# Reordering of adjacency-count sets and strip units in the first layer's work lists on the SP and Activation queues

A Trainium2 kernel in raw Bass, reviewed for correctness before it was run.

## The reference

~~~python
import numpy as np
import jax
import jax.numpy as jnp
def _softmax(x, axis=-1):
    return jax.nn.softmax(x, axis=axis)
def _gelu(x):
    return jax.nn.gelu(x, approximate=True)
def _silu(x):
    return jax.nn.silu(x)
def _sigmoid(x):
    return jax.nn.sigmoid(x)
def _layernorm(x, axis=-1, eps=1e-05):
    m = jnp.mean(x, axis=axis, keepdims=True)
    v = jnp.var(x, axis=axis, keepdims=True)
    return (x - m) / jnp.sqrt(v + eps)
def _scatter_add(tgt, idx, src, axis=0):
    return tgt.at[idx].add(src)
def _segment_sum(src, seg, n):
    return jax.ops.segment_sum(src, seg, n)
kernel_name = 'mk_gnn_preln_d1_gnn_r8_af5081'
def setup_inputs(seed: int=0):
    np.random.seed(seed)
    _w = jnp.asarray
    def _rec_inputs():
        import jax
        import jax.numpy as jnp
        _gk = jax.random.key(seed)
        x = -0.000202 + 1 * jax.random.normal(jax.random.fold_in(_gk, 1), (12500, 128), jnp.float32)
        src = jax.random.randint(jax.random.fold_in(_gk, 2), (200000,), 0, 12500, jnp.int32)
        dst = jax.random.randint(jax.random.fold_in(_gk, 3), (200000,), 0, 12500, jnp.int32)
        _o = jnp.argsort(dst, stable=True)
        src = src[_o]
        dst = dst[_o]
        return (x, src, dst)
    x, src, dst = _rec_inputs()
    def _L0_gnn_setup():
        import jax, jax.numpy as jnp
        import numpy as np
        N, E, F, H, L = (6250, 75000, 128, 128, 5)
        key = jax.random.key(seed)
        ks = jax.random.split(key, 16)
        s = 1.0 / np.sqrt(H)
        u = lambda k, shape: jax.random.uniform(k, shape, jnp.float32, -s, s)
        return {'x': jax.random.normal(ks[0], (N, F), jnp.float32), 'edge_index': jax.random.randint(ks[1], (2, E), 0, N, jnp.int64), 'enc_w1': u(ks[2], (H, F)), 'enc_b1': u(ks[3], (H,)), 'enc_w2': u(ks[4], (H, H)), 'enc_b2': u(ks[5], (H,)), 'conv_w': u(ks[6], (L, H, H)), 'gru_wih': u(ks[7], (3 * H, H)), 'gru_whh': u(ks[8], (3 * H, H)), 'gru_bih': u(ks[9], (3 * H,)), 'gru_bhh': u(ks[10], (3 * H,)), 'dec_w1': u(ks[11], (H, H)), 'dec_b1': u(ks[12], (H,)), 'dec_w2': u(ks[13], (F, H)), 'dec_b2': u(ks[14], (F,))}
    _L0_gnn_all = _L0_gnn_setup()
    _L0_gnn_in = {k: v for k, v in _L0_gnn_all.items() if k in ('enc_w1', 'enc_b1', 'enc_w2', 'enc_b2', 'conv_w', 'gru_wih', 'gru_whh', 'gru_bih', 'gru_bhh', 'dec_w1', 'dec_b1', 'dec_w2', 'dec_b2')}
    del _L0_gnn_all
    return {'x': x, 'src': src, 'dst': dst, 'L0_gnn_enc_w1': _L0_gnn_in['enc_w1'], 'L0_gnn_enc_b1': _L0_gnn_in['enc_b1'], 'L0_gnn_enc_w2': _L0_gnn_in['enc_w2'], 'L0_gnn_enc_b2': _L0_gnn_in['enc_b2'], 'L0_gnn_conv_w': _L0_gnn_in['conv_w'], 'L0_gnn_gru_wih': _L0_gnn_in['gru_wih'], 'L0_gnn_gru_whh': _L0_gnn_in['gru_whh'], 'L0_gnn_gru_bih': _L0_gnn_in['gru_bih'], 'L0_gnn_gru_bhh': _L0_gnn_in['gru_bhh'], 'L0_gnn_dec_w1': _L0_gnn_in['dec_w1'], 'L0_gnn_dec_b1': _L0_gnn_in['dec_b1'], 'L0_gnn_dec_w2': _L0_gnn_in['dec_w2'], 'L0_gnn_dec_b2': _L0_gnn_in['dec_b2']}
def reference(x, src, dst, L0_gnn_enc_w1, L0_gnn_enc_b1, L0_gnn_enc_w2, L0_gnn_enc_b2, L0_gnn_conv_w, L0_gnn_gru_wih, L0_gnn_gru_whh, L0_gnn_gru_bih, L0_gnn_gru_bhh, L0_gnn_dec_w1, L0_gnn_dec_b1, L0_gnn_dec_w2, L0_gnn_dec_b2):
    import jax
    import jax.numpy as jnp
    def _L0_gnn_ref(x, edge_index, enc_w1, enc_b1, enc_w2, enc_b2, conv_w, gru_wih, gru_whh, gru_bih, gru_bhh, dec_w1, dec_b1, dec_w2, dec_b2):
        import jax, jax.numpy as jnp
        import numpy as np
        N, E, F, H, L = (6250, 75000, 128, 128, 5)
        src, dst = (edge_index[0], edge_index[1])
        n_nodes = x.shape[0]
        h = jnp.maximum(x @ enc_w1.T + enc_b1, 0.0) @ enc_w2.T + enc_b2
        def step(h, w):
            m = h @ w
            agg = jax.ops.segment_sum(m[src], dst, num_segments=n_nodes)
            gi = agg @ gru_wih.T + gru_bih
            gh = h @ gru_whh.T + gru_bhh
            ir, iz, i_n = jnp.split(gi, 3, axis=1)
            hr, hz, h_n = jnp.split(gh, 3, axis=1)
            r = jax.nn.sigmoid(ir + hr)
            z = jax.nn.sigmoid(iz + hz)
            n = jnp.tanh(i_n + r * h_n)
            return ((1.0 - z) * n + z * h, None)
        h, _ = jax.lax.scan(step, h, conv_w)
        h = jnp.maximum(h, 0.0)
        out = jnp.maximum(h @ dec_w1.T + dec_b1, 0.0) @ dec_w2.T + dec_b2
        return jax.nn.sigmoid(out)
    edge_index = jnp.stack([src, dst])
    h = jnp.maximum(_layernorm(x, axis=-1), 0.0)
    x = x + _L0_gnn_ref(h, edge_index, L0_gnn_enc_w1, L0_gnn_enc_b1, L0_gnn_enc_w2, L0_gnn_enc_b2, L0_gnn_conv_w, L0_gnn_gru_wih, L0_gnn_gru_whh, L0_gnn_gru_bih, L0_gnn_gru_bhh, L0_gnn_dec_w1, L0_gnn_dec_b1, L0_gnn_dec_w2, L0_gnn_dec_b2)
    return x
_drawn_inputs = setup_inputs
def setup_inputs(seed=0):
    import zlib
    import numpy as np
    out = dict(_drawn_inputs(seed))
    spreads = {}
    factors = {'L0_gnn_enc_w1': 3.444,
     'L0_gnn_enc_b1': 5.835,
     'L0_gnn_enc_w2': 3.867,
     'L0_gnn_enc_b2': 9.198,
     'L0_gnn_conv_w': 4.2,
     'L0_gnn_gru_wih': 2.715,
     'L0_gnn_gru_whh': 21.298,
     'L0_gnn_gru_bih': 200.0,
     'L0_gnn_gru_bhh': 200.0,
     'L0_gnn_dec_b1': 8.0,
     'L0_gnn_dec_b2': 4.985}
    for name, (base, spread) in spreads.items():
        noise = np.random.default_rng([zlib.crc32(name.encode()), seed]).standard_normal(out[name].shape)
        drawn = base * np.exp(spread * noise) if base else spread * noise
        out[name] = jnp.asarray(drawn.astype(out[name].dtype))
    for name, factor in factors.items():
        out[name] = (out[name] * factor).astype(out[name].dtype)
    return out
~~~

## The kernel before

This version passed the check below.

Parts that the change does not touch are left out, as marked.

~~~python
from contextlib import ExitStack
import concourse.bass as bass
from concourse import mybir
P = 128
F32 = mybir.dt.float32
F32R = mybir.dt.float32r
BF16 = mybir.dt.bfloat16
FP16 = mybir.dt.float16
U8 = mybir.dt.uint8
U16 = mybir.dt.uint16
I16 = mybir.dt.int16
I32 = mybir.dt.int32
ALU = mybir.AluOpType
ACT = mybir.ActivationFunctionType
AX_X = mybir.AxisListType.X
N_NODES = 12500
N_EDGES = 200000
LAYERS = 5
H = 128
EPS = 1e-5
X_PARTS = 4
CHUNK = 512
J = CHUNK // P
CHUNKS = -(-N_NODES // CHUNK)
LAST = CHUNKS - 1
LAST_J = -(-(N_NODES - LAST * CHUNK) // P)
NODES_PAD = LAST * CHUNK + LAST_J * P
BLOCKS = NODES_PAD // P
TILES = -(-N_EDGES // P)
GT = 8
GROUPS = -(-TILES // GT)
GROUP_NODES = NODES_PAD // GROUPS
TILE_NODES = GROUP_NODES // GT
MARGIN = 64
ROWS = P
WINDOW = GROUP_NODES + 2 * MARGIN
PLACE = 2 * H
OLD = WINDOW - GROUP_NODES
STEPS = CHUNK // GROUP_NODES
ITER_TILES = STEPS * GT
TAIL_GROUPS = GROUPS - LAST * STEPS
SLOTS = 4
TILE_COLS = CHUNKS * ITER_TILES
GROUP_COLS = CHUNKS * STEPS
SUM_COLS = CHUNK + MARGIN
DENSE_CHUNKS = 13
FIRST_DENSE = 10
PIECE = 7
PIECES = BLOCKS // PIECE
UNITS = ((0, 4), (4, 7))
STRIP_UNITS = PIECES * len(UNITS)
RING_UNITS = 2 * len(UNITS)
PORTIONS = PIECES // 2
PORTION = 2 * PIECE
AHEAD, FRONT, LIGHT = 6, 12, 7
FIRST_BUILT, FIRST_STRIP = 6, 9
SUB = 4
SUBS = DENSE_CHUNKS * CHUNK // SUB
SET = 4
SET_PAIRS = SET // 2
PAIR_NODES = 2 * SUB
CHUNK_PAIRS = CHUNK // PAIR_NODES
CHUNK_SETS = CHUNK_PAIRS // SET_PAIRS
ALL_PAIRS = DENSE_CHUNKS * CHUNK_PAIRS
SETS = DENSE_CHUNKS * CHUNK_SETS
EIGHTH = 64
EIGHTHS = CHUNK // EIGHTH
HALF = EIGHTH // 2
EIGHTH_PAIRS = EIGHTH // PAIR_NODES
ALL_EIGHTHS = DENSE_CHUNKS * EIGHTHS
ROW = PIECE * EIGHTH
COUNT_BANKS = 3
G_LAST = 7
HOTS = 2
KEYS = BLOCKS * SUB
KEY_SETS = CHUNK // SUB
GRAIN = 16
WIN_ROWS = N_EDGES // GRAIN + 8
FIRST_COLS = -(-TILE_COLS // P)
KEY_BANKS = -(-2 * DENSE_CHUNKS * P // CHUNK)
def cuts(n, parts):
    return [(n * i + parts - 1) // parts for i in range(parts + 1)]
X_AT = cuts(LAST, X_PARTS)
assert GROUP_NODES * GROUPS == NODES_PAD and GROUPS % SLOTS == 0 and STEPS == 2 * SLOTS and TAIL_GROUPS == SLOTS
assert PLACE + WINDOW + ROWS // 2 <= CHUNK
assert MARGIN <= GROUP_NODES and TILE_NODES * GT == GROUP_NODES and FIRST_DENSE < DENSE_CHUNKS
assert PIECE * PIECES == BLOCKS and PIECES % 2 == 0 and KEYS <= CHUNK and KEYS < 2048
assert LAST % (2 * X_PARTS) == 0 and ALL_EIGHTHS % 2 == 0 and SET == 4
W_FOLD, W_HH, W_ENC1, W_ENC2, W_DEC1, W_DEC2 = 0, 3, 7, 8, 10, 11
W_CONV = (9, 6, 12, 13, 14)
W_BLOCKS = 15
W_LATER = 7
B_ENC1, B_ENC2, B_IH, B_HH, B_DEC1 = 0, 1, 2, 5, 8
B_COLS = 9
R, Z, N = 0, 1, 2
DUMP_ROWS = P
G_STEPS = 11
N_LOADS = 4
N_EDGE_LOADS = 4
N_CONSTS = 14
N_FLAGS = 5
def tiles_of(c, s):
    return min(GT, TILES - (c * STEPS + s) * GT) if isinstance(c, int) else GT
def in_turn(a, b):
    n = len(a) + len(b)
    both = [(len(a) and (2 * i + 1) * n / len(a), True, x) for i, x in enumerate(a)]
    both += [(len(b) and (2 * i + 1) * n / len(b), False, x) for i, x in enumerate(b)]
    return [(first, x) for _, first, x in sorted(both)]
def in_stages(*stages, between=None):
    for number in range(CHUNKS + len(stages) - 1):
        for s in reversed(range(len(stages))):
            chunk = number - s
            if stages[s] and 0 <= chunk <= LAST:
                stages[s](chunk, LAST_J if chunk == LAST else J)
        if between:
            between(number)
def wait(engine, semaphore, value):
    if not isinstance(value, int) or value > 0:
        engine.wait_ge(semaphore, value)
class Stage:
    def __init__(self, layer):
        self.layer = layer
        self.first = layer == 0
        self.dense = FIRST_DENSE if self.first else DENSE_CHUNKS
        self.c0 = self.dense
        self.gathered_chunks = LAST - self.dense
        self.steps = GROUPS - self.dense * STEPS
        self.n_pieces = self.dense * PIECES
        self.end = self.steps - LIGHT
        first, end = (self.c0 - 1, STEPS - 1), (LAST, TAIL_GROUPS - 1)
        self.groups = [divmod(g, STEPS) for g in range(first[0] * STEPS + first[1], end[0] * STEPS + end[1] + 1)]
        self.halves = 2 * (end[0] + 1) - (2 * first[0] + first[1] // SLOTS)
        self.staged = end[0] + 1 - first[0]
        self.moves = LAST - self.c0
        self.old_loads = (CHUNKS, 0) if self.first else (self.dense + 1, self.gathered_chunks)
        earlier = [Stage(n) for n in range(layer)]
        self.v = layer * CHUNKS
        self.group = sum(len(e.groups) for e in earlier) - (first[0] * STEPS + first[1])
        self.half = sum(e.halves for e in earlier) - (2 * first[0] + first[1] // SLOTS)
        self.iteration = sum(e.staged for e in earlier) - first[0]
        self.moved = sum(e.moves for e in earlier)
        self.move0 = self.moved - self.c0
        self.strips = sum(e.dense for e in earlier)
        self.old = [sum(e.old_loads[i] for e in earlier) for i in range(2)]
        self.tiles_before = [sum(tiles_of(c, s) for e in earlier for c, s in e.groups if s % SLOTS == slot) for slot in range(SLOTS)]
        self.spread_gru()
    def sets_to(self, step):
        if step < FIRST_BUILT:
            return -(-CHUNK_SETS * (step + 1) // FIRST_BUILT)
        return min(SETS, CHUNK_SETS - (CHUNK_SETS - SETS) * (step + 1 - FIRST_BUILT) // (self.end - FIRST_BUILT))
    def units_to(self, step):
        all_units = self.dense * STRIP_UNITS
        return max(0, min(all_units, -(-all_units * (step + 1 - FIRST_STRIP) // (self.end - FIRST_STRIP))))
    def widened_to(self, step):
        if step < FIRST_STRIP - 1:
            return 0
        return min(self.dense * STRIP_UNITS, self.units_to(step) + len(UNITS))
    def pieces_to(self, step):
        if step >= self.end:
            return self.n_pieces + (0 if self.layer == LAYERS - 1 else min(AHEAD, step + 1 - self.end))
        if self.first:
            return self.units_to(step) // len(UNITS)
        return FRONT - (FRONT - self.n_pieces) * (step + 1) // self.end
    def pieces_at(self, step):
        before = AHEAD if step < 0 else self.pieces_to(step - 1)
        return [divmod(m, PIECES) for m in range(before, self.pieces_to(step))]
    def strip_end(self, i):
        return next(t for t in range(-1, self.steps) if self.pieces_to(t) >= (i + 1) * PIECES)
    def spread_gru(self):
        ready = [(self.strip_end(i) + 2, i) for i in range(self.dense)]
        ready += [((d + 1) * STEPS + (2 if d < self.gathered_chunks - 1 else 1), self.dense + d) for d in range(self.gathered_chunks)]
        self.gru_at, at = {}, -3
        for step, chunk in sorted(ready) + [(self.steps, LAST)]:
            at = self.gru_at[chunk] = max(step, at + 3)
        self.order = sorted(self.gru_at, key=lambda chunk: self.gru_at[chunk])
        for i in range(self.dense - 1):
            assert self.gru_at[i] + 1 <= self.strip_end(i + 1)
        assert self.gru_at[LAST - 1] + 3 == self.gru_at[LAST] == self.steps
    def active(self, step):
        return [(chunk, step - self.gru_at[chunk] + 1) for chunk in self.order if 1 <= step - self.gru_at[chunk] + 1 <= G_LAST]
    def gathered(self, c, s):
        if not isinstance(c, int):
            at = self.c0 + 1
            return c * (2 * 16 * GT) + (self.gathered(at, s) - at * 2 * 16 * GT)
        slot = s % SLOTS
        return 16 * (self.tiles_before[slot] + sum(tiles_of(*g) for g in self.groups if g <= (c, s) and g[1] % SLOTS == slot))
    def number_of(self, chunk):
        return self.order.index(chunk)
    def late_portion(self):
        return (self.dense * J - 1) // PORTION
    def piece(self, i, p):
        if not self.first and isinstance(i, int) and i == 0:
            late = (Stage(self.layer - 1).late_portion(), PORTIONS - 1)
            order = [portion for portion in range(PORTIONS) if portion not in late] + list(late)
            return 2 * order[p // 2] + p % 2
        return p
    def unit(self, i, p, u):
        return (i + self.strips) * STRIP_UNITS + (p * len(UNITS) + u)
    def pieces_loaded(self, i, p):
        return (i + self.strips) * (16 * PIECES // 2) + 16 * (p // 2 + 1)
    def old_loaded(self, d, kind):
        return d * 16 + 16 * (self.old[kind] + 1)
def gnn(nc, x, src, dst, dst_next, firsts, group_firsts, dst_rows, windows, weights, biases, dec_b2, out):
    table = [nc.dram_tensor(f"table{i}", (NODES_PAD, 2 * H), F32, kind="Internal").ap() for i in range(2)]
    folded = nc.dram_tensor("folded", (LAYERS, P, 3 * H), F32, kind="Internal").ap()
    states = nc.dram_tensor("states", (CHUNKS, P, CHUNK), F32, kind="Internal").ap()
    adjacency = nc.dram_tensor("adjacency", (DENSE_CHUNKS, P, PIECES, EIGHTHS * ROW), U8, kind="Internal").ap()
    keys = nc.dram_tensor("keys", (P, 2 * SUBS), F32, kind="Internal").ap()
    sums = nc.dram_tensor("sums", (NODES_PAD + DUMP_ROWS, H), F32, kind="Internal").ap()
# ... lines 210 to 216 left out
    with ctx:
        def sb(name, shape, dt=F32):
            return ctx.enter_context(nc.sbuf_tensor(name, shape, dt))
        def ps(name):
            return ctx.enter_context(nc.psum_tensor(name, [P, CHUNK], F32))
        def sem(name):
            return ctx.enter_context(nc.semaphore(name))
# ... lines 224 to 258 left out
        room = early_room.enter_context(nc.sbuf_tensor("room", [P, ROOM + HOT_ROOM], F32))
# ... lines 260 to 350 left out
        four_ps = ctx.enter_context(nc.psum_tensor("four_ps", [P, 4 * CHUNK], F32))
# ... lines 352 to 453 left out
        def _(sp):
# ... lines 455 to 460 left out
            def turn(count):
                if not isinstance(count, int):
                    sp.sem_inc(turns[3], 1)
            def store_state(c, j, ready, count):
# ... lines 465 to 498 left out
            def load_old(c, j, buffer, last_use):
                if last_use is not None:
                    sp.wait_ge(gru, 5 * last_use + 3)
                    turn(last_use)
# ... lines 503 to 507 left out
                    load_x(n, c, j)
            def new_table(layer, v, n, c, j):
                if layer < LAYERS - 1:
                    store_table((layer + 1) % 2, v + CHUNKS, c, j)
                else:
                    store_out(n, c, j)
            def store_eighth(e):
                sp.wait_ge(counts_out, (e + 1) * EIGHTH_PAIRS)
                c, q = divmod(e, EIGHTHS)
                sp.dma_start(adjacency[c, :, :, q * ROW:(q + 1) * ROW], eighth_rows[:, e % 2, :, :]).then_inc(counts_stored[e % 2], 16)
            def load_keys(c):
                wait(sp, hot, (c - 1) * CHUNK_SETS)
                sp.dma_start(chunk_keys[c % 2].rearrange("p (i s) -> p i s", i=2),
                             keys.rearrange("p (i c s) -> c p i s", i=2, s=KEY_SETS)[c, :, :, :]).then_inc(keys_loaded[c % 2], 16)
            def load_piece(k, i, p):
                wait(sp, expanded, (i + k.strips) * STRIP_UNITS + (p - 2) * len(UNITS) + len(UNITS))
                if k.first and p == 0:
                    for u in range(2):
                        sp.wait_ge(counts_stored[u], 16 * (i + 1) * EIGHTHS // 2)
                sp.dma_start(raw[:, p % 2, :, :].rearrange("p q e -> p (q e)"), adjacency[i, :, k.piece(i, p), :]).then_inc(raw_loaded[p % 2], 16)
            def load_portion(layer, portion, stored):
                sp.wait_ge(table_stored, 16 * (CHUNKS * layer + stored + 1))
                a = portion * PORTION
                sp.dma_start(parts[:, a:a + PORTION, :, :].rearrange("p k i f -> p k (i f)").bitcast(F32),
                             table[layer % 2][a * P:(a + PORTION) * P, :].rearrange("(k p) f -> p k f", p=P)).then_inc(parts_loaded[portion], 16)
            def last_chunk_of(portion):
                return min(LAST, ((portion + 1) * PORTION - 1) // J)
            def next_portion(k, portion):
                if k.layer < LAYERS - 1:
                    sp.wait_ge(unit_used, (k.strips + k.dense - 1) * STRIP_UNITS + (portion + 1) * 2 * len(UNITS))
                    stored = max(k.number_of(c) for c in range(portion * PORTION // J, last_chunk_of(portion) + 1))
                    load_portion(k.layer + 1, portion, stored)
            def next_portions(k, step):
                late = k.late_portion()
                for portion in range(PORTIONS - 1):
                    used = (k.dense - 1) * PIECES + 2 * portion + 2
                    if portion != late and k.pieces_to(step - 2) < used <= k.pieces_to(step - 1):
                        next_portion(k, portion)
                if step == k.gru_at[k.dense - 1] + 5:
                    next_portion(k, late)
            def first_layer(k):
                following = Stage(1)
                def load_after(i, p):
                    i, p = divmod(i * PIECES + p + 2, PIECES)
                    if i < k.dense:
                        load_piece(k, i, p)
                    else:
                        load_piece(following, i - k.dense, p)
                sp.wait_ge(state_stored, 16 * CHUNKS)
                sp.wait_ge(keys_out, KEY_BANKS)
                sp.dma_start(keys, edge_keys).then_inc(keys_stored, 16)
                load_portion(0, 0, LAST)
                sp.wait_ge(key_cols_there, 1)
                load_old(k.order[0], J, 0, None)
                sp.wait_ge(keys_stored, 16)
                load_keys(0)
                load_keys(1)
                for portion in range(1, PORTIONS):
                    load_portion(0, portion, LAST)
                def states_and_tables(step):
                    for chunk, t in k.active(step):
                        n, j = k.order.index(chunk), LAST_J if chunk == LAST else J
                        if t == 4:
                            if n + 1 < CHUNKS:
                                after = k.order[n + 1]
                                load_old(after, LAST_J if after == LAST else J, 0, n)
                            new_state(0, n, None, chunk, j)
                        if t == 5:
                            new_table(0, n, None, chunk, j)
                def after_unit(n):
                    n += len(UNITS)
                    if n < k.dense * STRIP_UNITS and n % len(UNITS) == len(UNITS) - 1:
                        load_after(*divmod(n // len(UNITS), PIECES))
                def after_set(m):
                    done = (m + 1) * SET_PAIRS
                    if done % EIGHTH_PAIRS == 0:
                        store_eighth(done // EIGHTH_PAIRS - 1)
                    if (m + 1) % CHUNK_SETS == 0 and 2 <= (m + 1) // CHUNK_SETS + 1 < DENSE_CHUNKS:
                        load_keys((m + 1) // CHUNK_SETS + 1)
                for step in range(k.steps):
                    work = in_turn(range(k.units_to(step - 1), k.units_to(step)), range(k.sets_to(step - 1), k.sets_to(step)))
                    if not work:
                        states_and_tables(step)
                    for at, (is_unit, n) in enumerate(work):
                        if at == min(2, len(work) - 1):
                            states_and_tables(step)
                        if is_unit:
                            after_unit(n)
                        else:
                            after_set(n)
                    if step == FIRST_STRIP - 1:
                        load_piece(k, 0, 0)
                        load_piece(k, 0, 1)
                        load_after(0, 0)
                    if step >= k.end:
                        for i, p in k.pieces_at(step):
                            load_after(i, p)
                    if step == k.end + 1:
                        sp.wait_ge(built, ALL_PAIRS)
                        sp.dma_start(w[:, W_DEC1 * H:(W_DEC2 + 1) * H], weights[:, W_DEC1 * H:(W_DEC2 + 1) * H]).then_inc(weights_again, 16)
                    next_portions(k, step)
                for step in range(k.steps, k.steps + G_LAST):
                    states_and_tables(step)
                load_fold(1)
                next_portion(k, PORTIONS - 1)
            def layers(k):
                layer, c0 = k.layer, k.c0
                last_layer = layer == LAYERS - 1
                following = None if last_layer else Stage(layer + 1)
                def load_after(i, p):
                    i, p = divmod(i * PIECES + p + 2, PIECES)
                    if i < DENSE_CHUNKS:
                        load_piece(k, i, p)
                    elif following:
                        load_piece(following, i - DENSE_CHUNKS, p)
                def states_and_tables(step):
                    for chunk, t in k.active(step):
                        v, n, j = k.v + k.order.index(chunk), k.order.index(chunk), LAST_J if chunk == LAST else J
                        if t == 4:
                            new_state(layer, v, n, chunk, j)
                            if chunk < DENSE_CHUNKS - 1:
                                load_old(chunk + 1, J, 0, v)
                            if chunk == DENSE_CHUNKS - 1:
                                load_old(LAST, LAST_J, 0, v)
                            if DENSE_CHUNKS <= chunk < LAST - 1:
                                load_old(chunk + 1, J, 1, v)
                        if t == (7 if last_layer else 5):
                            new_table(layer, v, n, chunk, j)
                load_old(0, J, 0, k.v - 1)
                for i, p in k.pieces_at(-1):
                    load_after(i, p)
                for step in range(k.steps + G_LAST):
                    if step < k.steps:
                        for i, p in k.pieces_at(step):
                            load_after(i, p)
                    if step == 1:
                        load_old(c0, J, 1, k.v - 1)
                    states_and_tables(step)
                    next_portions(k, step)
                if not last_layer:
                    load_fold(layer + 1)
                next_portion(k, PORTIONS - 1)
            def general():
                def one_chunk(layer, c, j):
                    v = c + layer * CHUNKS
                    wait(sp, gru, 5 * (v - 1) + 3)
                    sp.sem_inc(turns[3], 1)
                    wait(sp, g_turned, v)
                    sp.dma_start(h_old[0][:, 0:j * P], states[c, :, 0:j * P]).then_inc(h_loaded[0], 16)
                    sp.dma_start(by_tile(sum_rows, j), chunk_rows(sums[0:NODES_PAD, :], c, j)).then_inc(g_rows, 16)
                    new_state(layer, v, c, c, j)
                    new_table(layer, v, c, c, j)
                for layer in range(LAYERS):
                    sp.wait_ge(state_stored, 16 * CHUNKS * (layer + 1))
                    sp.wait_ge(g_zeros, layer + 1)
                    sp.dma_start(sums.rearrange("(p r) f -> p (r f)", p=P), zeros).then_inc(g_cleared, 16)
                    sp.wait_ge(g_scattered[layer], 16 * TILES)
                    one_chunk(layer, 0, J)
                    with sp.Fori(1, LAST) as c:
                        one_chunk(layer, c, J)
                    one_chunk(layer, LAST, LAST_J)
# ... lines 669 to 748 left out
        def _(act):
# ... lines 750 to 808 left out
            def make_table(v, j, rows=table_ps):
                act.wait_ge(table_sum, v + (CHUNKS + 1))
                act.wait_ge(table_stored, 16 * (v + CHUNKS))
                nc.scalar.activation(by_half[:, 0:j, 0, :], by_tile(rows, j), ACT.Copy).then_inc(table_hi, 1)
            def relu_state(v, n, j):
                act.wait_ge(gru, 5 * v + 5)
                wait(act, dec1_done, n)
                nc.scalar.activation(relu_h[:, 0:j * P], h_new[:, 0:j * P], ACT.Relu).then_inc(relu_ready, 1)
            def relu_first(n, j):
                act.wait_ge(dec1_done, n + 1)
                wait(act, dec2_done, n)
                nc.scalar.activation(decT[:, 0:j * P], table_ps[:, 0:j * P], ACT.Relu, bias=b[:, B_DEC1:B_DEC1 + 1]).then_inc(decT_ready, 1)
            def sigmoid_out(n, j):
                act.wait_ge(dec_biased, n + 1)
                nc.scalar.activation(out_stage[:, 0:j * P], out_stage[:, 0:j * P], ACT.Sigmoid).then_inc(dec_sig, 1)
            def count_edges(q):
                eighth, j = divmod(q, EIGHTH_PAIRS)
                if j == 0:
                    wait(act, counts_stored[eighth % 2], 16 * (eighth // 2))
                act.wait_ge(built, q + 1)
                nc.scalar.activation(eighth_counts[:, eighth % 2, :, j * SUB:(j + 1) * SUB],
                                     count_banks[q % COUNT_BANKS][:, 0:KEYS].rearrange("p (k d) -> p k d", d=SUB), ACT.Copy).then_inc(counts_out, 1)
            def expand_unit(k, i, p, u):
                a, e = UNITS[u]
                unit = k.unit(i, p, u)
                act.wait_ge(raw_loaded[p % 2], k.pieces_loaded(i, p))
                if k.first:
                    wait(act, unit_used, unit - (len(UNITS) - 1))
                else:
                    wait(act, unit_used, unit - (RING_UNITS - 1))
                if k.layer == 1 and i == 0 and u == 0:
                    if p == 0:
                        act.wait_ge(unit_used, k.strips * STRIP_UNITS)
                    if p == 1:
                        act.wait_ge(hot, SETS)
                        for side in range(2):
                            act.wait_ge(counts_stored[side], 16 * ALL_EIGHTHS // 2)
                to = counts[:, 0 if k.first else p % 2, a:e, :].rearrange("p k (q d) -> p k q d", d=EIGHTH)
                nc.scalar.activation(to, raw[:, p % 2, :, a * EIGHTH:e * EIGHTH].rearrange("p q (k d) -> p k q d", d=EIGHTH),
                                     ACT.Copy).then_inc(expanded, 1)
            def expand(k, i, p):
                for u in range(len(UNITS)):
                    expand_unit(k, i, p, u)
            def strip_done(k, i):
                act.wait_ge(unit_used, (i + k.strips + 1) * STRIP_UNITS)
                nc.scalar.activation(strip_sum[:, :].rearrange("p (q s d) -> p q d s", s=2, d=HALF),
                                     strip_ps[:, :].rearrange("p (q d s) -> p q d s", s=2, d=HALF), ACT.Copy).then_inc(strip_out, 1)
            def chunk_step(layer, t, v, n, j):
                last_layer = layer == LAYERS - 1
                if t == 1:
                    gates(v, j)
                if t == 2:
                    candidate(v, j)
                if t == 3 and last_layer:
                    relu_state(v, n, j)
                if t == 4:
                    (relu_first(n, j) if last_layer else make_table(v, j))
                if t == 6 and last_layer:
                    sigmoid_out(n, j)
            def first_layer(k):
                following = Stage(1)
                def gru_steps(step, *now):
                    for chunk, t in k.active(step):
                        n, j = k.order.index(chunk), LAST_J if chunk == LAST else J
                        if t in now and t == 2:
                            gates(n, j)
                        if t in now and t == 3:
                            candidate(n, j)
                        if t in now and t == 4:
                            make_table(n, j, r_ps)
                def unit_after(n):
                    i, m = divmod(n, STRIP_UNITS)
                    if m == 0 and i > 0:
                        strip_done(k, i - 1)
                    n += len(UNITS)
                    if n < k.dense * STRIP_UNITS:
                        i, m = divmod(n, STRIP_UNITS)
                        expand_unit(k, i, *divmod(m, len(UNITS)))
                for step in range(k.steps):
                    gru_steps(step, 2, 3)
                    work = in_turn(range(k.units_to(step - 1), k.units_to(step)), range(k.sets_to(step - 1), k.sets_to(step)))
                    for at, (is_unit, n) in enumerate(work):
                        if at == min(3, len(work) - 1):
                            gru_steps(step, 4)
                        if is_unit:
                            unit_after(n)
                        else:
                            for q in range(n * SET_PAIRS, (n + 1) * SET_PAIRS):
                                count_edges(q)
                    if not work:
                        gru_steps(step, 4)
                    if step == FIRST_STRIP - 1:
                        expand_unit(k, 0, 0, 0)
                        expand_unit(k, 0, 0, 1)
                    if step >= k.end:
                        for i, p in k.pieces_at(step):
                            expand(following, i - k.dense, p)
                            if p == 0:
                                strip_done(k, k.dense - 1)
                for step in range(k.steps, k.steps + G_LAST):
                    gru_steps(step, 2, 3, 4)
            def layers(k):
                layer = k.layer
                following = None if layer == LAYERS - 1 else Stage(layer + 1)
                def widen(i, p):
                    if i < DENSE_CHUNKS:
                        expand(k, i, p)
                    else:
                        expand(following, 0, p)
                    if p == 0 and i > 0:
                        strip_done(k, i - 1)
                def gru_steps(step):
                    active = k.active(step)
                    for chunk, t in active:
                        if t != 3:
                            chunk_step(layer, t, k.v + k.order.index(chunk), k.order.index(chunk), LAST_J if chunk == LAST else J)
                    for chunk, t in active:
                        if t == 3:
                            chunk_step(layer, t, k.v + k.order.index(chunk), k.order.index(chunk), LAST_J if chunk == LAST else J)
                for i, p in k.pieces_at(-1):
                    widen(i, p)
                for step in range(k.steps):
                    for i, p in k.pieces_at(step):
                        widen(i, p)
                    if not following and step == k.steps - LIGHT:
                        strip_done(k, DENSE_CHUNKS - 1)
                    gru_steps(step)
                for step in range(k.steps, k.steps + G_LAST):
                    gru_steps(step)
            def general():
                def one_chunk(layer, c, j):
                    v = c + layer * CHUNKS
                    gates(v, j)
                    candidate(v, j)
                    if layer < LAYERS - 1:
                        make_table(v, j)
                    else:
                        relu_state(v, c, j)
                        relu_first(c, j)
                        sigmoid_out(c, j)
                for layer in range(LAYERS):
                    one_chunk(layer, 0, J)
                    with act.Fori(1, LAST) as c:
                        one_chunk(layer, c, J)
                    one_chunk(layer, LAST, LAST_J)
            choose(act, general, first_layer, layers)
        @block.vector
        def _(dve):
            n_prep = [0]
            def done(instruction):
                n_prep[0] += 1
                instruction.then_inc(prep, 1)
                dve.wait_ge(prep, n_prep[0])
            def on_each(row, n):
                return row.rearrange("p (t f) -> p t f", t=1).broadcast_to([P, n, row.shape[1]])
            def along(values, n):
                return values.rearrange("p (t f) -> p t f", f=1).broadcast_to([P, values.shape[1], n])
            ops = nc.vector
            dve.wait_ge(edges_loaded, 16 * N_EDGE_LOADS)
            dve.wait_ge(consts, N_CONSTS)
            done(ops.tensor_copy(first_f, first_i))
# ... lines 970 to 1091 left out
            def select_next(k, c, s, end):
                if s + 1 < STEPS:
                    if not (isinstance(c, int) and c == LAST and s + 1 >= end):
                        select(k, c, s + 1)
                else:
# ... lines 1097 to 1102 left out
            def combine(k, c, s):
# ... lines 1104 to 1107 left out
                ops.tensor_reduce(rows[:, :], agg_ps[s % 2][:, 0:2 * H].rearrange("p (i f) -> p f i", i=2), AX_X, ALU.add).then_inc(combined, 1)
                if (s + 1) % SLOTS == 0 and not (isinstance(c, int) and c == LAST):
                    stage_src(c + 1, s // SLOTS)
            def add(k, c, s, sum_used=None):
# ... lines 1112 to 1116 left out
                if s == 0:
                    if sum_used is not None:
                        dve.wait_ge(gates_ps, 4 * sum_used + 4)
                    whole = CHUNK - MARGIN
# ... lines 1121 to 1197 left out
            def first_layer(k):
# ... lines 1199 to 1210 left out
                for cols in cols_ps:
                    ops.tensor_copy(cols, numbers[:, 0:ROWS].bitcast(F32)).then_inc(cols_there, 1)
                dve.wait_ge(cols_there, len(cols_ps))
                dve.wait_ge(key_cols_there, 1)
                stage_src(c0 - 1, 1)
# ... lines 1216 to 1221 left out
                for step in range(k.steps):
                    c, s = c0 + step // STEPS, step % STEPS
                    a, e = min(SETS, k.sets_to(step - 1) + 1), min(SETS, k.sets_to(step) + 1)
                    at = cuts(e - a, 4)
                    for m in range(a + at[0], a + at[1]):
# ... lines 1227 to 1249 left out
            def chunk_step(layer, t, v, n, j, h):
# ... lines 1251 to 1253 left out
                if t == 3:
                    after_candidate(layer, v, n, j, h)
                if t == 4 and not last_layer:
                    low_halves(v + CHUNKS, j)
                if t == 5 and last_layer:
# ... lines 1259 to 1291 left out
            def general():
                def one_tile(layer, t):
                    g = G_STEPS * t
                    if not (isinstance(t, int) and t == 0):
                        dve.wait_ge(g_scattered[layer], 16 * t)
                    elif layer > 0:
# ... lines 1298 to 1342 left out
        def _(pe):
# ... lines 1344 to 1482 left out
            def sum_piece(k, i, p):
                for u in range(len(UNITS)):
                    sum_unit(k, i, p, u)
            def first_layer(k):
# ... lines 1487 to 1504 left out
                for step in range(k.steps):
# ... lines 1506 to 1511 left out
                    gru_steps(step, 2, 4)
                    for is_unit, n in in_turn(range(k.units_to(step - 1), k.units_to(step)), range(k.sets_to(step - 1), k.sets_to(step))):
                        if is_unit:
                            i, m = divmod(n, STRIP_UNITS)
                            sum_unit(k, i, *divmod(m, len(UNITS)))
                        else:
                            build_counts(n)
# ... lines 1519 to 1614 left out
BUILD_ROOM = (PORTIONS - 2) * PORTION * 2 * H
HOT_ROOM = SET * KEYS // 2 + SET * P // 2
ROOM = (BLOCKS * 2 * H + 2 * PIECE * CHUNK + 2 * PIECE * CHUNK // 4 + SLOTS * GT * 2 * H + 2 * GT * ROWS)
def kernel(x, src, dst, L0_gnn_enc_w1, L0_gnn_enc_b1, L0_gnn_enc_w2, L0_gnn_enc_b2, L0_gnn_conv_w, L0_gnn_gru_wih,
# ... lines 1619 to 1622 left out
    def padded(index, filler, n):
        out = np.full(n, filler, np.int32)
        out[:len(index)] = np.asarray(index)
        return out
    def columns(flat):
# ... lines 1628 to 1654 left out
    aps = [nc.dram_tensor(f"in_{k}", a.shape, mybir.dt.from_np(a.dtype), kind="ExternalInput").ap() for k, a in arrays.items()]
    out = nc.dram_tensor("out", (NODES_PAD, H), F32, kind="ExternalOutput").ap()
# ... lines 1657 to 1660 left out
~~~

## The change

In the first layer each step interleaves two kinds of work: units of a dense strip, and sets of edge counts that build the adjacency. The change adds `sets_first`, which moves each run of sets ahead of the unit that stood just before it. It applies this to the lists that SP and ScalarE walk. Count banks are then evacuated and eighths stored a little earlier, while the order within sets and within units stays the same.

~~~diff
--- before.py
+++ after.py
@@ -105,8 +105,14 @@
     n = len(a) + len(b)
     both = [(len(a) and (2 * i + 1) * n / len(a), True, x) for i, x in enumerate(a)]
     both += [(len(b) and (2 * i + 1) * n / len(b), False, x) for i, x in enumerate(b)]
     return [(first, x) for _, first, x in sorted(both)]
+def sets_first(work):
+    work = list(work)
+    for at in range(len(work) - 1):
+        if work[at][0] and not work[at + 1][0]:
+            work[at], work[at + 1] = work[at + 1], work[at]
+    return work
 def in_stages(*stages, between=None):
     for number in range(CHUNKS + len(stages) - 1):
         for s in reversed(range(len(stages))):
             chunk = number - s
@@ -584,9 +590,9 @@
                         store_eighth(done // EIGHTH_PAIRS - 1)
                     if (m + 1) % CHUNK_SETS == 0 and 2 <= (m + 1) // CHUNK_SETS + 1 < DENSE_CHUNKS:
                         load_keys((m + 1) // CHUNK_SETS + 1)
                 for step in range(k.steps):
-                    work = in_turn(range(k.units_to(step - 1), k.units_to(step)), range(k.sets_to(step - 1), k.sets_to(step)))
+                    work = sets_first(in_turn(range(k.units_to(step - 1), k.units_to(step)), range(k.sets_to(step - 1), k.sets_to(step))))
                     if not work:
                         states_and_tables(step)
                     for at, (is_unit, n) in enumerate(work):
                         if at == min(2, len(work) - 1):
@@ -885,9 +891,9 @@
                         i, m = divmod(n, STRIP_UNITS)
                         expand_unit(k, i, *divmod(m, len(UNITS)))
                 for step in range(k.steps):
                     gru_steps(step, 2, 3)
-                    work = in_turn(range(k.units_to(step - 1), k.units_to(step)), range(k.sets_to(step - 1), k.sets_to(step)))
+                    work = sets_first(in_turn(range(k.units_to(step - 1), k.units_to(step)), range(k.sets_to(step - 1), k.sets_to(step))))
                     for at, (is_unit, n) in enumerate(work):
                         if at == min(3, len(work) - 1):
                             gru_steps(step, 4)
                         if is_unit:
~~~

## The check

The check is the build for the chip, then a run in the instruction-level simulator with its race detector on. The run must end, and the outputs must be finite and agree with the reference within bounds. The ways it can end:

A. it passes
B. a data race: two accesses to the same memory (SBUF, PSUM or DRAM) that nothing orders, a PSUM bank conflict among them
C. a semaphore race: a wait that different increments can meet, or an increment or clear that is not ordered with a wait and can change what the wait sees
D. deadlock or hang: instructions wait on each other for ever, whether the build finds the cycle, the simulator stops, or the run times out
E. NaN or inf turns up in an output or on the way
F. wrong values: finite, but they differ from the reference by more than the check allows
G. a read of memory that was never written or still holds another tile's data, or an access out of bounds
H. the build refuses the kernel: no space, an operand or instruction that the hardware rules do not allow, or a check of the builder such as low-precision accumulation
I. the chip stops the program with an error

## The review, before the run

**What the helper does.** One left-to-right pass swaps every (unit, set) neighbour pair. A unit is carried right past the run of sets that follows it, until the next unit or the end of the step. Nothing is lost or duplicated, and each kind keeps its own order. SP and ACT use the new list. PE still walks plain `in_turn(...)` and calls `sum_unit` and `build_counts` in the old order. PE is therefore one unit behind ACT's new order wherever a set follows a unit.

**Units and expansion: safe.** ACT's `unit_after(n)` expands unit n+2 and waits for `unit_used` ≥ n+1. PE's unit n needs the expansion made at `unit_after(n-2)`. The sets now ahead of that call stand before unit n-1 on PE, so PE has already built them. The lead of two units covers the shift.

**Count banks: safe.** `count_edges(q)` still waits `built >= q + 1` and the parity's `counts_stored`. The order of q is unchanged, so bank and `eighth_counts` reuse is ordered as before.

**SP: safe.** `store_eighth` moves earlier but waits for `counts_out`. `load_piece` waits for `expanded` and `counts_stored`, and the stores it depends on are issued no later than before. `states_and_tables` shifts by at most a set or so, and no ACT set needs a store that sits behind it.

**GRU call at position 3: safe.** PE runs its `gru_steps(step, 2, 4)` before its work loop, so `make_table` does not depend on where the sets stand.

**Strip hand-over: least trust.** `unit_after(n)` does more than expand. With `m == 0 and i > 0` it first calls `strip_done(k, i - 1)`, which copies `strip_ps` to `strip_sum` and increments `strip_out`. `strip_ps` is one 512-column bank with no index by strip. PE's first unit of strip i must therefore wait for that increment before it starts a new accumulation there. PE's `sum_unit` body is not shown, but without such a wait the earlier version would overwrite the bank before its copy. That hand-over has no lead: ACT performs it at the same list position where PE needs it.

Numbers: STRIP_UNITS = 28, dense = 10, steps = 116 and end = 109.
- `units_to(s)` = ceil(2.8·(s−8)), so `units_to(18)` = 28 and `units_to(19)` = 31. Step 19 holds units 28, 29 and 30, and unit 28 opens strip 1.
- `sets_to(18)` = 32 + ceil(384·13/103) = 81 and `sets_to(19)` = 85. Step 19 holds sets 81 to 84.
- `in_turn` places units at 2.33, 7 and 11.67, and sets at 1.75, 5.25, 8.75 and 12.25.
- PE order: S81 U28 S82 U29 S83 U30 S84.
- ACT order after `sets_first`: S81 S82 U28 S83 U29 S84 U30.

After S81, ACT enters `count_edges(164)` and waits for `built >= 165`. PE produces that in `build_counts(82)`, which stands behind `sum_unit` of unit 28. That unit waits for `strip_out` ≥ 1. Only `strip_done(k, 0)` raises it, and on ACT this now stands behind S82. PE waits for ACT and ACT waits for PE. No other engine increments either semaphore, and both queues issue in order, so the cycle never opens.

In the earlier order ACT ran S81, then `strip_done(0)`, then S82. Its only need was `unit_used >= 28`, which step 18 had already met.

Earlier steps do not show this, because unit 0 has `i == 0` and no strip opens between units 1 and 27. The random sorted `dst` should keep the run on the fast path, not `general()`.

**Shapes, numerics, memory.** No operand, dtype, address or semaphore target changes. If the run ended, its values would be the same.

Chances: A 5%, B 1%, C 1%, D 91%, E 0.5%, F 0.5%, G 0.5%, H 0.5%, I 0%.

Forecast: D

## The result

The version deadlocked.

~~~text
DeadlockException: Deadlock detected!
simulate(): machine quiescent with 13 timeline(s) still parked — deadlock:
  core 0 I-18248: parked on SemWait { wait: SyncWait { sync_type: semaphore, id: 171, ant_name: Some("built"), wait_mode: sem_ge_imm, wait_value: Some(166), wait_reg: None }, receive_overhead_ns: 7 }
  core 0 I-18249: parked on DeviceAcquire { device: Engine { engine: DVE, component: WAIT_STAGE }, role: OTHER, parts: DeviceParts { mask: 65535, mode: 0 } }
  core 0 I-18250: parked on DeviceAcquire { device: Engine { engine: DVE, component: WAIT_STAGE }, role: OTHER, parts: DeviceParts { mask: 65535, mode: 0 } }
  core 0 I-18251: parked on DeviceAcquire { device: Engine { engine: DVE, component: WAIT_STAGE }, role: OTHER, parts: DeviceParts { mask: 65535, mode: 0 } }
  core 0 I-18252: parked on DeviceAcquire { device: Engine { engine: DVE, component: WAIT_STAGE }, role: OTHER, parts: DeviceParts { mask: 65535, mode: 0 } }
  core 0 I-18255: parked on DeviceAcquire { device: Engine { engine: DVE, component: WAIT_STAGE }, role: OTHER, parts: DeviceParts { mask: 65535, mode: 0 } }
  core 0 I-30209: parked on SemWait { wait: SyncWait { sync_type: semaphore, id: 186, ant_name: Some("strip_out"), wait_mode: sem_ge_imm, wait_value: Some(1), wait_reg: None }, receive_overhead_ns: 12 }
  core 0 I-3923: parked on SemWait { wait: SyncWait { sync_type: semaphore, id: 154, ant_name: Some("summed"), wait_mode: sem_ge_reg, wait_value: None, wait_reg: Some("Pool_tmp_3920") }, receive_overhead_ns: 8 }
  core 0 I-597: parked on SemWait { wait: SyncWait { sync_type: semaphore, id: 172, ant_name: Some("counts_out"), wait_mode: sem_ge_imm, wait_value: Some(168), wait_reg: None }, receive_overhead_ns: 0 }
  core 0 I-7643: parked on SemWait { wait: SyncWait { sync_type: semaphore, id: 171, ant_name: Some("built"), wait_mode: sem_ge_imm, wait_value: Some(165), wait_reg: None }, receive_overhead_ns: 8 }
  core 0 I-7645: parked on DeviceAcquire { device: Engine { engine: Activation, component: WAIT_STAGE }, role: OTHER, parts: DeviceParts { mask: 65535, mode: 0 } }
  core 0 I-7647: parked on DeviceAcquire { device: Engine { engine: Activation, component: WAIT_STAGE }, role: OTHER, parts: DeviceParts { mask: 65535, mode: 0 } }
  core 0 I-7649: parked on DeviceAcquire { device: Engine { engine: Activation, component: WAIT_STAGE }, role: OTHER, parts: DeviceParts { mask: 65535, mode: 0 } }
  Core 0: PE waits for ACT, ACT waits for PE.
  The program has branches, so an instruction said to be still to come may never run.
[cut]
~~~

## The repair

A later version passed the same check. Against the failing version:

~~~diff
--- before.py
+++ after.py
@@ -103,19 +103,19 @@
     return min(GT, TILES - (c * STEPS + s) * GT) if isinstance(c, int) else GT
 def in_turn(a, b):
     n = len(a) + len(b)
     both = [(len(a) and (2 * i + 1) * n / len(a), True, x) for i, x in enumerate(a)]
     both += [(len(b) and (2 * i + 1) * n / len(b), False, x) for i, x in enumerate(b)]
     return [(first, x) for _, first, x in sorted(both)]
 def sets_first(work):
     work = list(work)
     for at in range(len(work) - 1):
-        if work[at][0] and not work[at + 1][0]:
+        if work[at][0] and work[at][1] % STRIP_UNITS and not work[at + 1][0]:
             work[at], work[at + 1] = work[at + 1], work[at]
     return work
 def in_stages(*stages, between=None):
     for number in range(CHUNKS + len(stages) - 1):
         for s in reversed(range(len(stages))):
             chunk = number - s
             if stages[s] and 0 <= chunk <= LAST:
                 stages[s](chunk, LAST_J if chunk == LAST else J)
         if between:
~~~

## Why

The fault is that two in-order queues walk the same work in different orders, and one piece of that work is a hand-over between them. The change wraps the lists of SP and Activation in `sets_first`. PE keeps `for is_unit, n in in_turn(...)`.

**The counts.** STRIP_UNITS is 14·2 = 28, and SET_PAIRS is 2. For the first layer `steps` is 116 and `end` is 109.
- `units_to(18)` = ceil(2.8·10) = 28 and `units_to(19)` = ceil(2.8·11) = 31, so step 19 holds units 28, 29 and 30.
- `sets_to(18)` = 32 + ceil(384·13/103) = 81 and `sets_to(19)` = 32 + ceil(384·14/103) = 85, so step 19 holds sets 81 to 84.

**Code order on PE, step 19:** S81 U28 S82 U29 S83 U30 S84. `sum_unit` of unit 28 stands before `build_counts(82)`.

**Code order on Activation, step 19:** S81 S82 U28 S83 U29 S84 U30. `count_edges(164)`, the first pair of set 82, stands before `unit_after(28)`. Unit 28 gives i = 1 and m = 0, so `unit_after` would run `strip_done(k, 0)`, whose copy ends in `.then_inc(strip_out, 1)`.

**The waits.** Activation runs `act.wait_ge(built, q + 1)` with q = 164, that is 165. This is the parked wait I-7643. The two pairs of set 82 come from PE's `build_counts(82)`, which is behind unit 28.

PE is parked on `strip_out` at 1, I-30209. That line carries no engine name, but SP, Pool, DVE and Activation are accounted for by the other waits, and the tool says "PE waits for ACT, ACT waits for PE." The increment is behind set 82 on Activation, so neither queue can move.

Nothing earlier trips it. Unit 0 has i = 0, and units 1 to 27 open no strip.

SP is a victim. `counts_out` at 168 is `store_eighth(20)`, reached at `after_set(83)`, and Activation has not counted past pair 163. The DVE wait on `built` at 166 also needs set 82. The Pool wait on `summed` is consistent with a downstream stall.

**The repair.** It adds one condition, `work[at][1] % STRIP_UNITS`, so a unit whose number is a multiple of 28 is never moved. Sets can then jump only over units that open no strip. Every opener has the same sets before it on Activation as on PE.

In step 19 Activation now runs S81 U28 S82 S83 U29 S84 U30. `strip_done(0)` asks only for `unit_used` of 28, which PE's step 18 supplies. Sets may still pass U29 and U30, because their expansions are issued two units ahead. By this order the repair removes the cycle and does not silence the check, and the repaired version passed.

The condition also holds unit 0 in place. That was not needed, since `i > 0` is false there, and it is harmless. SP's list changes too because it shares the helper. Whether SP's reordering with unit 28 moved would be harmless by itself is not run.

**Not settled.** The PE line that waits for `strip_out` lies in parts left out, so its place inside unit 28 is inferred from the parked wait. The body of `build_counts` is left out too, so that it raises `built` once for each pair is inferred from the printed waits and the tool's cycle. The lines behind the DVE and Pool waits are also left out.

## On a chip

It should hang on a chip too. The overview page of the Trainium skill says that engines run their own instruction streams and synchronise only through semaphores, and its page on debugging hangs lists unsatisfiable semaphore waits as a cause. The order of the waits comes from the code and the tool message; no chip run is shown.

## The review in hindsight

The review was right. The deciding step was to notice that `unit_after(n)` "does more than expand", and that the strip hand-over "has no lead", unlike the two-unit lead of the expansions. It then wrote out both queues for step 19 and predicted the two parked values, `built >= 165` and `strip_out` ≥ 1, which are the ones the tool printed.

It inferred the PE wait on `strip_out` from `strip_ps` being one bank with no index by strip, and said that the `sum_unit` body was not printed. That was sound.

One claim went further than its evidence: "No other engine increments either semaphore". Parts of the PE, DVE and Pool code are left out, so only the absence of another increment in the printed lines could be stated. The tool's PE and Activation cycle bears it out. The review did not follow DVE, which parked on `built` at 166, but DVE is not named in the tool's cycle.

## What to carry to other kernels

When one engine's work list is reordered and another engine keeps the old order, write both lists side by side for a step where a boundary falls. For each item that moved, ask what else its function does besides the main work, such as a copy that frees a buffer and raises a semaphore. A hand-over with a lead may survive a shift smaller than that lead, which has to be checked item by item. A hand-over must not be moved behind work that waits for something the other queue does after it has waited for that hand-over.
